# A change to a kernel

A Trainium2 kernel in raw Bass. Each change is traced through the code before it is run; then its result is given, and at the end why.

## The inputs

The reference program's inputs, by name, type and shape:

~~~text
x: float32 [32, 32, 512]
cond_128: float32 [32, 128]
fside_S_0: float32 [32]
L0_cond_weight: float32 [32, 8, 9]
L0_cond_c_weight: float32 [32, 128]
L0_ffn_w_gate: float32 [8, 170, 64]
L0_ffn_w_up: float32 [8, 170, 64]
L0_ffn_w_down: float32 [8, 64, 170]
L1_cond_W0: float32 [128, 128]
L1_cond_b0: float32 [128]
L1_cond_W1: float32 [128, 128]
L1_cond_b1: float32 [128]
L1_cond_W2: float32 [128, 8]
L1_cond_b2: float32 [8]
L1_cond_weight: float32 [8, 32, 32, 1]
L1_cond_bias_k: float32 [8, 32]
L1_ffn_gate_w: float32 [32, 512]
L1_ffn_expert_w: float32 [32, 512, 512]
L1_ffn_expert_b: float32 [32, 512]
~~~

## The kernel

This version passes the check below. Parts that the changes do not touch are left out, as marked.

~~~python
import concourse.bass as bass
from concourse import mybir
from contextlib import ExitStack
F32 = mybir.dt.float32
F32R = mybir.dt.float32r
BF16 = mybir.dt.bfloat16
I32 = mybir.dt.int32
U32 = mybir.dt.uint32
ALU = mybir.AluOpType
ACT = mybir.ActivationFunctionType
AX = mybir.AxisListType
P = 128
NB, CH, D = 32, 32, 512
TOK = NB * CH
NT = TOK // P
# ... lines 16 to 19 left out
OCT = 8
IN8, HID8, OUT8 = D // OCT, 170, D // OCT
OB = P // OCT
HC = -(-HID8 // OB)
HALF = TOK // 2
TPH = NT // 2
BW = HC * IN8
KC = 8
E = 32
DC = D // P
U = 8
NW = 2 * U
# ... lines 32 to 50 stand in the diff
    "nets": (("cond", NB), ("cwt", CH), ("w0", P), ("w1", P), ("w2", KC), ("b01", 2), ("rows", CH + KC)),
    "mix": (("perm", OCT * P // 2), ("wrep", CH * KC), ("bkr", KC)),
    "kept": (("cbf", CB_W // 2), ("gwt", DC * E), ("rec", NT * 2 * 4)),
}
NETS, MIX, KEPT = (sum(w for _, w in GROUPS[g]) for g in ("nets", "mix", "kept"))
def split(ap, group):
    out, at = [], 0
    for _, w in GROUPS[group]:
# ... lines 59 to 61 left out
def build_adaln_ffn(nc, a):
    ctx = ExitStack()
    with ctx:
# ... lines 65 to 67 left out
        r_tab = dram("r_tab", (2 * TOK, D), F32)
        r_tab_v = r_tab.rearrange("(p j k) d -> p j k d", j=NT, k=2)
        slots = dram("slots", ((CHUNKS + 1) * P * E, 4), I32)
        slots_v = slots.rearrange("(c p e) w -> c p e w", p=P, e=E)
# ... lines 72 to 77 left out
        def put(name, shape, dt, at):
            return nc.alloc_sbuf_tensor_at(name, shape, dt, offset=at)
        def own(name, shape, dt):
            n = 4 if dt != BF16 else 2
            for s in shape[1:]:
                n *= s
            return put(name, shape, dt, region(n))
        class Cursor:
            def __init__(self, at, size):
                self.at, self.end = at, at + size
            def put(self, name, shape, dt):
                n = 4 if dt != BF16 else 2
                for s in shape[1:]:
                    n *= s
                t = put(name, shape, dt, self.at)
                self.at += -(-n // 32) * 32
                assert self.at <= self.end, name
                return t
        MB = R * HC * P * 4
        YB = R * TOK * 4
# ... lines 98 to 135 left out
        prod = sw.put("prod", [P, CH, KC], F32)
        aggt = sw.put("aggt", [P, CH], F32)
        convt = put("convt", [P, 2, R, P], F32, r_yr)
        ex = Cursor(r_w, EARLY * DC * D * 4 + 2 * MB + 2 * YB + 2 * HC * HALF * 4 + HC * D * 4)
        wbuf = ex.put("wbuf", [P, NW, DC, D], F32)
# ... lines 141 to 147 stand in the diff
        cbf, gwt, rec = split(kept[:], "kept")
        cbf = cbf.bitcast(BF16)
        gwt = gwt.rearrange("p (c e) -> p c e", e=E)
# ... lines 151 to 158 stand in the diff
        attx = own("attx", [P, NT, KC], F32)
        aggb = own("aggb", [P, NT], F32)
        wsc = own("wsc", [P, 3], F32)
        thr = own("thr", [P, 3], F32)
        nthr = own("nthr", [P, 3], F32)
# ... lines 164 to 166 left out
        ix = own("ix", [P, 8], U32)
        oh = own("oh", [P, 2, E], F32)
        gap_th = own("gap_th", [P, 2], F32)
        gap, th = gap_th[:, 0:1], gap_th[:, 1:2]
        comb = own("comb", [P, NT, E], F32)
# ... lines 172 to 183 stand in the diff
        PG, PU = bank[2:4], bank[5:7]
        PD = (bank[4], bank[7])
        G, UU, DN = bank[0:2], bank[2:4], bank[5:7]
        BY, BT = bank[4], bank[7]
        EBB = (DN[0], G[1], UU[1], DN[1])
        XT, RS = bank[0:2], bank[2:4]
# ... lines 190 to 193 left out
        def sem(name):
            return ctx.enter_context(nc.semaphore(name))
        wc_in, cf_in, nets_in, mix_in, sel_in, kept_in, eb_in = (
            sem(s) for s in ("wc_in", "cf_in", "nets_in", "mix_in", "sel_in", "kept_in", "eb_in"))
        base_in = [sem(f"base_in{m}") for m in range(3)]
        XPG = (0, 1, 2, 4, 8)
# ... lines 200 to 206 stand in the diff
        att_mm, att_max, att_exp, att_done = (sem(s) for s in ("att_mm", "att_max", "att_exp", "att_done"))
        attx_mm, attx_done, mix_done = (sem(s) for s in ("attx_mm", "attx_done", "mix_done"))
        asum_done, scale_mm, thr_done, tern_done = (sem(s) for s in ("asum_done", "scale_mm", "thr_done", "tern_done"))
        pg_mm, pg_done, pu_mm, pu_done, pd_mm, pd_done = (sem(s) for s in ("pg_mm", "pg_done", "pu_mm", "pu_done", "pd_mm", "pd_done"))
        conv_mm, convt_done, y0hi_done, y0lo_done = (sem(s) for s in ("conv_mm", "convt_done", "y0hi_done", "y0lo_done"))
        g_mm, u_mm, silu_done, h_done, hhi_done, hlo_done = (sem(s) for s in ("g_mm", "u_mm", "silu_done", "h_done", "hhi_done", "hlo_done"))
        d_mm, acc_done = sem("d_mm"), sem("acc_done")
        y_mm, y_done, yt_mm, yt_done, lg_mm = (sem(s) for s in ("y_mm", "y_done", "yt_mm", "yt_done", "lg_mm"))
        y_stored = [sem(f"y_stored{i}") for i in range(2)]
        gap_done, th_done, choice_done, pos_mm, slots_done, combt_done, eb_mm, acc2_done = (
            sem(s) for s in ("gap_done", "th_done", "choice_done", "pos_mm", "slots_done", "combt_done", "eb_mm", "acc2_done"))
        recs_out = sem("recs_out")
# ... lines 219 to 236 stand in the diff
        def batches_by(i):
            return min(len(BATCHES), (i + 1) * len(BATCHES) // (TABLES - 1))
# ... lines 239 to 241 left out
        def _(sp):
# ... lines 243 to 250 left out
            sp.dma_start(kept[:], a["kept"]).then_inc(kept_in, 16)
            sp.dma_start(eb[:], a["eb"]).then_inc(eb_in, 16)
# ... lines 253 to 316 stand in the diff
        @block.gpsimd
        def _(pool):
            for g in range(NT):
                pool.wait_ge(y0hi_done, g + 1)
                nc.gpsimd.tensor_tensor(y0lo[:, :, P * g:P * (g + 1)], convt[:, g % 2], y0hi[:, :, P * g:P * (g + 1)].bitcast(F32), ALU.subtract).then_inc(y0lo_done, 1)
# ... lines 322 to 332 stand in the diff
                                            in_=rec[:, j, k], in_offset=None).then_inc(recs_out, 16)
# ... lines 334 to 372 stand in the diff
            act.dma_start(cf[:], a["cf"]).then_inc(cf_in, 16)
            for m in range(3):
# ... lines 375 to 377 left out
                nc.scalar.activation(mag[:], base[:, m], ACT.Abs, accum_out=asum[:, m:m + 1]).then_inc(asum_done, 1)
            for hm, bcol, h, hd in ((h1_mm, 0, h1, h1_done), (h2_mm, 1, h2, h2_done)):
                act.wait_ge(hm, 1)
                nc.scalar.activation(h[:], BY[:, NB * bcol:NB * (bcol + 1)], ACT.Gelu, bias=b01[:, bcol:bcol + 1]).then_inc(hd, 1)
                if bcol == 0:
                    act.wait_ge(cb_mm, 1)
                    for h_ in range(2):
                        nc.scalar.activation(cb[:].rearrange("p n c -> p (n c)")[:, 512 * h_:512 * (h_ + 1)], CBB[h_][:], ACT.Copy).then_inc(cb_done, 1)
            def conv_hi(g):
                act.wait_ge(convt_done, g + 1)
                nc.scalar.activation(y0hi[:, :, P * g:P * (g + 1)], convt[:, g % 2], ACT.Copy).then_inc(y0hi_done, 1)
# ... lines 389 to 394 left out
            def down_table(k):
                act.wait_ge(pd_mm, k + 1)
# ... lines 397 to 434 left out
            def combt_evac(half):
# ... lines 436 to 438 left out
                nc.scalar.activation(combT[:, TPH * half:TPH * (half + 1)].rearrange("e j t -> e (j t)"),
                                     (G[1], BY)[half][0:E, :], ACT.Copy).then_inc(combt_done, 1)
            def weight_tanh(j):
                act.wait_ge(gap_done, j + 1)
                nc.scalar.activation(th, gap, ACT.Tanh, scale=0.5).then_inc(th_done, 1)
            act.wait_ge(tern_done, 3)
            for half in range(2):
# ... lines 446 to 466 left out
                if half == 0:
                    weight_tanh(TPH - 2)
            combt_evac(0)
            weight_tanh(NT - 2)
            y_evac(NT - 1)
# ... lines 472 to 494 stand in the diff
            act.wait_ge(out_done, 16 * NT)
        @block.vector
        def _(dve):
            chain = [0]
            def link(*results):
                for ins in results:
                    chain[0] += 1
                    ins.then_inc(dve_chain, 1)
                dve.wait_ge(dve_chain, chain[0])
            dve.wait_ge(cf_in, 16)
            dve.wait_ge(ctx_mm, 1)
            nc.vector.tensor_tensor(diag[:], BT[0:NB, 0:CH].unsqueeze(1).to_broadcast([NB, NB, CH]),
                                    ident[0:NB, 0:NB].unsqueeze(2).to_broadcast([NB, NB, CH]), ALU.mult).then_inc(diag_done, 1)
            def scales(m0, m1):
                dve.wait_ge(scale_mm, min(m0 + 1, 2))
                link(nc.vector.tensor_scalar(wsc[:, m0:m1], BT[:, 32 + m0:32 + m1], 1.0 / (OCT * HID8 * IN8), None, ALU.mult))
                nc.vector.engine_nop().then_inc(thr_done, 1)
                link(nc.vector.tensor_scalar(thr[:, m0:m1], wsc[:, m0:m1], 0.5, None, ALU.mult),
                     nc.vector.tensor_scalar(nthr[:, m0:m1], wsc[:, m0:m1], -0.5, None, ALU.mult))
            def quantize(m):
                link(nc.vector.tensor_scalar(low[:], base[:, m], nthr[:, m:m + 1], None, ALU.is_lt))
                nc.vector.scalar_tensor_tensor(tern[:, m], base[:, m], thr[:, m:m + 1], low[:], ALU.is_gt, ALU.subtract).then_inc(tern_done, 1)
# ... lines 517 to 567 left out
            def hidden(n):
# ... lines 569 to 573 left out
                nc.vector.tensor_tensor(htmp[:, n % 2], UU[n % 2][:], stmp[:, n % 2], ALU.mult).then_inc(h_done, 1)
            def hid_lo(n):
                dve.wait_ge(hhi_done, n + 1)
                nc.vector.tensor_tensor(hlo[:, n % HC], htmp[:, n % 2], hhi[:, n % HC].bitcast(F32), ALU.subtract).then_inc(hlo_done, 1)
            def acc_evac(j):
                if j == 0:
                    dve.wait_ge(acc_in, 16)
                dve.wait_ge(d_mm, j + 1)
                nc.vector.scalar_tensor_tensor(acc[:, j], DN[j % 2][:], sud[:, 0:1], acc[:, j], ALU.mult, ALU.add).then_inc(acc_done, 1)
            def choose(j):
                dve.wait_ge(lg_mm, j + 1)
                link(nc.vector.max(mx[:], logit_bank(j)[:, 0:E]))
                nc.vector.tensor_tensor(gap, mx[:, 0:1], mx[:, 1:2], ALU.subtract).then_inc(gap_done, 1)
# ... lines 587 to 589 left out
                nc.vector.tensor_tensor(amat[:, j], oh[:, 0], oh[:, 1], ALU.add).then_inc(amat_done, 1)
            def weigh(j):
# ... lines 592 to 594 left out
                nc.vector.scalar_tensor_tensor(comb[:, j], oh[:, 1], rec[:, j, 1, 2:3].bitcast(F32), comb[:, j], ALU.mult, ALU.add).then_inc(choice_done, 1)
            def place(j):
                dve.wait_ge(pos_mm, j + 1)
                link(nc.vector.scalar_tensor_tensor(lg[:], position_bank(j)[:, E:2 * E], float(E), iota, ALU.mult, ALU.add))
                for k in range(2):
                    link(nc.vector.scalar_tensor_tensor(junk[:], iota, ix[:, k:k + 1], lg[:], ALU.is_equal, ALU.mult, accum_out=sidf[:, k:k + 1]))
                nc.vector.tensor_copy(sid[:, j], sidf[:]).then_inc(slots_done, 1)
                dve.wait_ge(slots_done, j + 1)
# ... lines 603 to 608 stand in the diff
                    n = half * HC + c
                    hidden(n)
# ... lines 611 to 614 left out
                    if half == 1:
# ... lines 616 to 618 left out
                            choose(TPH - 1)
                        if c == 6:
# ... lines 621 to 627 stand in the diff
                        choose(j - 2)
                        weigh(j - 2)
# ... lines 630 to 636 left out
            weigh(NT - 2)
            place(NT - 2)
# ... lines 639 to 710 stand in the diff
                nc.vector.tensor_tensor(acc[:, j], acc[:, j], parts[:, j, 1], ALU.add).then_inc(sum_done, 1)
        @block.tensor
        def _(pe):
            mm = nc.tensor.matmul
# ... lines 715 to 723 left out
            def table(k, m, banks, made, used):
# ... lines 725 to 729 left out
                v.then_inc(made, 1)
# ... lines 731 to 735 left out
            mm(BT[0:NB, 0:CH], ones[0:1, 0:NB], rows[0:1, 0:CH], start=False, stop=True).then_inc(ctx_mm, 1)
            mm(BY[:, 0:NB], w0s, cond, start=True, stop=True).then_inc(h1_mm, 1)
            for b in range(1, NPT):
                conv(0, b)
            def scale(m0, m1):
# ... lines 741 to 777 left out
            def hidden(n, half):
# ... lines 779 to 784 left out
                for banks, tab, used, made in ((G, mg, silu_done, g_mm), (UU, mu, h_done, u_mm)):
# ... lines 786 to 791 left out
                    v.then_inc(made, 1)
            def y(j):
# ... lines 794 to 796 left out
                mm(BY[:], bd[:, j], acc[:, j], start=True, stop=True).then_inc(y_mm, 1)
            def yt(j):
# ... lines 799 to 804 left out
            def logits(j):
# ... lines 806 to 813 left out
            def positions(j):
# ... lines 815 to 817 left out
                for t in range(j):
                    mm(position_bank(j)[:, E:2 * E], cbf[:, B_ONE:B_ONE + P], amat[:, t], start=(t == 0), stop=False)
                mm(position_bank(j)[:, E:2 * E], cbf[:, B_UP:B_UP + P], amat[:, j], start=(j == 0), stop=True).then_inc(pos_mm, 1)
            def bias(j):
                if j >= TPH:
# ... lines 823 to 829 stand in the diff
                        **({6: (positions, j - 2)} if t >= 2 else {})}
            def weights_across(half):
                pe.wait_ge(choice_done, (half + 1) * TPH)
                if half == 1:
# ... lines 834 to 837 left out
            def down(j):
                half, t = divmod(j, TPH)
                if j >= 2:
# ... lines 841 to 846 stand in the diff
                for c in range(HC):
                    if t == 0:
                        pe.wait_ge(hhi_done, half * HC + c + 1)
                        pe.wait_ge(hlo_done, half * HC + c + 1)
                    for part, h in enumerate((hhi, hlo)):
                        v = mm(DN[j % 2][:], h[:, c, P * t:P * (t + 1)], md[:, c], start=(c == 0 and part == 0), stop=(c == HC - 1 and part == 1))
                    if c == HC - 1:
                        v.then_inc(d_mm, 1)
# ... lines 855 to 857 left out
            for half in range(2):
# ... lines 859 to 870 left out
                pe.wait_ge(pd_done, OCT)
# ... lines 872 to 881 left out
            positions(NT - 1)
            weights_across(1)
            for j in range(2, TPH):
                bias(j)
# ... lines 886 to 943 stand in the diff
    x = i["x"]
    out = {}
    xp = np.zeros((R, CH, NB, QW), f)
# ... lines 947 to 990 left out
    S = np.zeros((OCT, OCT, OCT), f)
    S[0, 0, 0] = 1
    for n in range(1, OCT):
        S[0, n, n] = S[n, 0, n] = 1
        S[n, n, 0] = -1
# ... lines 996 to 1006 left out
    cf = np.zeros((P, CF_W), f)
    cf[:, C_ID:C_ID + P] = np.eye(P)
    cf[:, C_IO:C_IO + E] = np.arange(E)
    cf[:, C_MK:C_MK + NPT] = np.arange(P)[:, None] // CH == np.arange(NPT)
# ... lines 1011 to 1016 stand in the diff
    o["cbf"] = bf16_bits(cb)
    rec = np.zeros((P, NT, 2, 4), np.int32)
    tok = np.arange(TOK).reshape(NT, P).T
# ... lines 1020 to 1040 left out
~~~

## The check

Each version is built for the chip and then run in the instruction-level simulator with its race detector on. The run must end, and the outputs must be finite and agree with the reference within bounds. A version can fail by a data race, a semaphore race, a deadlock, NaN or inf, wrong values, a read of memory that it has not written, or a refusal by the build. The simulator fills memory that was never written with NaN and refuses most reads of bytes that still belong to an earlier tile.

## Change 1, to the kernel above

~~~diff
--- before.py
+++ after.py
@@ -32,19 +32,34 @@
 EARLY, MIDDLE = 3, 12
 LAG = 5
 XU = 2
-G0 = E // U
-PACE = 12
 CHUNKS = TOK // P
-XMAX = 16
-assert PACE >= U and G0 % 2 == 0 and 2 * TOK // P <= XMAX
+XMAX = 32
+assert 2 * TOK // P + E // 2 <= XMAX
 PADROW = 1 << 20
+NA, NQ, QUAD, PAIR = 16, 4, P // 4, P // 2
+FULL_A, EXTRA, FULL_B, PAIRS, QUADS = NQ, 1, NA - NQ, 4, 2
+TS = FULL_A + EXTRA + FULL_B + PAIRS + QUADS
+FIRST_B = FULL_A + EXTRA + FULL_B
+assert NA + 2 * PAIRS + 4 * QUADS == E and NA <= NW
+BIG = float(1 << 20)
+def groups(t):
+    if t == FULL_A:
+        return [(QUAD * q, QUAD, q, 1) for q in range(NQ)]
+    if t < FIRST_B:
+        return [(0, P, t - (t > FULL_A), 0)]
+    if t < FIRST_B + PAIRS:
+        return [(PAIR * q, PAIR, 2 * (t - FIRST_B) + q, 0) for q in range(2)]
+    return [(QUAD * q, QUAD, 2 * PAIRS + 4 * (t - FIRST_B - PAIRS) + q, 0) for q in range(4)]
+def released(b):
+    return max(t for t in range(FIRST_B) if any(g[2] == b for g in groups(t))) + 1
 C_ID = 0
 C_IO = C_ID + P
 C_MK = C_IO + E
 C_TRI = C_MK + NPT
 C_THR = C_TRI + E
 C_ONE = C_THR + CHUNKS
-CF_W = C_ONE + P
+C_PC = C_ONE + P
+CF_W = C_PC + 1
 B_UP, B_ONE = 0, P
 CB_W = 2 * P
 GROUPS = {
@@ -141,7 +156,15 @@
         yg = [ex.put(f"yg{i}", [P, D], F32) for i in range(U)]
         xT = [ex.put(f"xT{i}", [P, DC, P], F32) for i in range(2)]
         res = [ex.put(f"res{i}", [P, D], F32) for i in range(U)]
-        recs = ex.put("recs", [P, E + XU, 4], I32)
+        recs = ex.put("recs", [P, TS + XU, 4], I32)
+        counts = ex.put("counts", [E, 4], F32)
+        cnt, incl, excl, cap = (counts[:, i:i + 1] for i in range(4))
+        more = ex.put("more", [E, 1], F32)
+        before = ex.put("before", [E, XMAX], F32)
+        inside = ex.put("inside", [E, XMAX], F32)
+        lst = ex.put("lst", [1, 4 * XMAX + 1], F32)
+        todo = ex.put("todo", [1, 2 * XMAX + 1], I32)
+        order_b = ex.put("order_b", [1, E - NA], I32)
         parts = put("parts", [P, NT, 2, D], F32, r_w)
         cf = own("cf", [P, CF_W], F32)
         kept = own("kept", [P, KEPT], F32)
@@ -151,8 +174,6 @@
         rec = rec.bitcast(I32).rearrange("p (j k w) -> p j k w", k=2, w=4)
         eb = own("eb", [E, D], F32)
         bd = own("bd", [P, NT, P], F32)
-        src = own("src", [P, U], I32)
-        dst = own("dst", [P, U, 2], I32)
         amat = own("amat", [P, NT, E], BF16)
         att = own("att", [NB, KC], F32)
         sm = own("sm", [NB, 4], F32)
@@ -172,12 +193,14 @@
         junk = own("junk", [P, E], F32)
         sidf = own("sidf", [P, 2], F32)
         sid = own("sid", [P, NT, 2], I32)
-        counts = own("counts", [E, 2], F32)
-        cnt, incl = counts[:, 0:1], counts[:, 1:2]
-        more = own("more", [E, 1], F32)
-        before = own("before", [E, XMAX], F32)
-        lst = own("lst", [1, 2 * XMAX + 1 + XMAX], F32)
-        todo = own("todo", [1, 2 * XMAX + 1], I32)
+        keys = own("keys", [E, E], F32)
+        keyc = own("keyc", [E, 1], F32)
+        ranks = own("ranks", [E, 3], F32)
+        rank_a, rank_b, is_a = (ranks[:, i:i + 1] for i in range(3))
+        at_rank = own("at_rank", [E, E], F32)
+        below = own("below", [E, E], F32)
+        taken = own("taken", [E, E], F32)
+        order_a = own("order_a", [1, NA], I32)
         bank = [ctx.enter_context(nc.psum_tensor(f"bank{i}", [P, 512], F32)) for i in range(8)]
         CONV = bank[0:2]
         CBB = bank[2:4]
@@ -200,7 +223,7 @@
         xp_in = [sem(f"xp_in{g}") for g in range(len(XPG) - 1)]
         acc_in = sem("acc_in")
         pads_in = sem("pads_in")
-        w_in = [sem(f"w_in{u}") for u in range(U)]
+        w_in = [sem(f"w_in{b}") for b in range(NW)]
         dve_chain = sem("dve_chain")
         ctx_mm, diag_done, cb_mm, cb_done = (sem(s) for s in ("ctx_mm", "diag_done", "cb_mm", "cb_done"))
         h1_mm, h1_done, h2_mm, h2_done = (sem(s) for s in ("h1_mm", "h1_done", "h2_mm", "h2_done"))
@@ -219,18 +242,24 @@
         combt_mm, amat_done = sem("combt_mm"), sem("amat_done")
         cnt_mm, more_done, incl_mm, before_done, list_mm, todo_done = (
             sem(s) for s in ("cnt_mm", "more_done", "incl_mm", "before_done", "list_mm", "todo_done"))
-        recs_in, src_ready, dst_ready = sem("recs_in"), sem("src_ready"), sem("dst_ready")
+        RECS = (1, 2, FULL_A + EXTRA, FIRST_B, FIRST_B + PAIRS, TS)
+        recs_in = [sem(f"recs_in{g}") for g in range(len(RECS))]
+        hist_a_mm, rank_a_done, order_a_mm, order_a_done = (sem(s) for s in ("hist_a_mm", "rank_a_done", "order_a_mm", "order_a_done"))
+        rank_b_done, order_b_mm, order_b_done = (sem(s) for s in ("rank_b_done", "order_b_mm", "order_b_done"))
         further_in = [sem(f"further_in{u}") for u in range(XU)]
         yg_in = [sem(f"yg_in{b}") for b in range(U)]
         res_out = [sem(f"res_out{b}") for b in range(U)]
         part_in = [sem(f"part_in{j}") for j in range(NT)]
-        yg_zero, pool_steps = sem("yg_zero"), sem("pool_steps")
+        pool_steps = sem("pool_steps")
         xt_mm, xt_done, r_mm, res_done = (sem(s) for s in ("xt_mm", "xt_done", "r_mm", "res_done"))
         sum_done, out_done = sem("sum_done"), sem("out_done")
         ident = cf[:, C_ID:C_ID + P]
         iota = cf[:, C_IO:C_IO + E]
         bmask = cf[:, C_MK:C_MK + NPT]
         ones = cf[:, C_ONE:C_ONE + P]
+        def recs_group(t):
+            g = next(i for i, end in enumerate(RECS) if t < end)
+            return recs_in[g], 16 * sum(len(groups(i)) for i in range(RECS[g - 1] if g else 0, RECS[g]))
         block = ctx.enter_context(nc.Block())
         TABLES = 2 * OCT
         BATCHES = [(g, b) for g in range(2, NT) for b in range(NPT)]
@@ -253,64 +282,64 @@
             sp.dma_start(acc[:], a["x"].rearrange("(j p) d -> p j d", p=P)).then_inc(acc_in, 16)
             sp.dma_start(slots.rearrange("(c p e) w -> p c (e w)", p=P, e=E),
                          a["pads"].unsqueeze(1).to_broadcast([P, CHUNKS + 1, 4 * E])).then_inc(pads_in, 16)
-            def load_w(e, b, u):
-                sp.dma_start(wbuf[:, bass.ds(b, 1)].rearrange("p a c d -> p a (c d)"),
-                             a["w"][bass.ds(e, 1)].rearrange("a p c d -> p a (c d)")).then_inc(w_in[u], 16)
-            sp.wait_ge(pd_mm, OCT)
-            sp.wait_ge(mix_done, NT)
-            for t in range(EARLY):
-                load_w(t, t, t % U)
+            def load_w(e, b):
+                sp.dma_start(wbuf[:, b], a["w"][bass.ds(e, 1)].rearrange("a p c d -> p (a c) d")).then_inc(w_in[b], 16)
+            def chosen_a(r):
+                return sp.value_load(order_a[0:1, r:r + 1], min_val=0, max_val=E - 1)
+            def chosen_b(r):
+                return sp.value_load(order_b[0:1, r:r + 1], min_val=0, max_val=E - 1)
             def store_y(j):
                 sp.wait_ge(y_done, j + 1)
                 sp.dma_start(y_tab[P * j:P * (j + 1)], yv[:, j % 2]).then_inc(y_stored[j % 2], 16)
             for j in range(NT):
                 if j == TPH:
+                    sp.wait_ge(pd_mm, OCT)
+                    sp.wait_ge(mix_done, NT)
+                    sp.wait_ge(order_a_done, 1)
+                    for r in range(EARLY):
+                        load_w(chosen_a(r), r)
                     sp.wait_ge(u_mm, 2 * HC)
                     sp.wait_ge(g_mm, 2 * HC)
                 if TPH <= j < NT - 1:
-                    for t in range(EARLY, MIDDLE):
-                        if (t - EARLY) * (TPH - 1) // (MIDDLE - EARLY) == j - TPH:
-                            if t >= U:
-                                sp.wait_ge(w_in[t % U], 16)
-                            load_w(t, t, t % U)
+                    for r in range(EARLY, MIDDLE):
+                        if (r - EARLY) * (TPH - 1) // (MIDDLE - EARLY) == j - TPH:
+                            load_w(chosen_a(r), r)
                 store_y(j)
+            def load_recs(t, e, p0, w, c):
+                sp.dma_start(recs[p0:p0 + w, t], slots_v[c, 0:w, bass.ds(e, 1)].rearrange("p e w -> p (e w)")).then_inc(recs_group(t)[0], 16)
+            sp.wait_ge(d_mm, NT)
             sp.wait_ge(recs_out, 2 * NT * 16)
-            sp.dma_start(recs[:, 0:E], slots_v[0]).then_inc(recs_in, 16)
+            for t in range(FIRST_B):
+                for p0, w, r, c in groups(t):
+                    load_recs(t, chosen_a(r), p0, w, c)
             sp.wait_ge(yg_in[0], 16)
-            for t in range(MIDDLE, NW):
-                sp.wait_ge(r_mm, t - MIDDLE + 1)
-                sp.wait_ge(w_in[t % U], 16)
-                load_w(t, t, t % U)
+            for r in range(MIDDLE, NA):
+                load_w(chosen_a(r), r)
+            sp.wait_ge(order_b_done, 1)
+            for t in range(FIRST_B, TS):
+                for p0, w, r, c in groups(t):
+                    e = chosen_b(r)
+                    load_recs(t, e, p0, w, c)
+            for r in range(E - NA):
+                e = chosen_b(r)
+                sp.wait_ge(w_in[r], 16)
+                sp.wait_ge(r_mm, released(r))
+                load_w(e, r)
             def load_further(e, c, u):
-                sp.dma_start(recs[:, E + u], slots_v[bass.ds(c, 1), :, bass.ds(e, 1), :].rearrange("c p e w -> (c p) (e w)")).then_inc(further_in[u], 16)
+                sp.dma_start(recs[:, TS + u], slots_v[bass.ds(c, 1), :, bass.ds(e, 1), :].rearrange("c p e w -> (c p) (e w)")).then_inc(further_in[u], 16)
             sp.wait_ge(todo_done, 1)
-            bodies = sp.value_load(todo[0:1, 2 * XMAX:2 * XMAX + 1], min_val=0, max_val=XMAX // XU - 1)
-            further = []
-            for u in range(XU):
-                e = sp.value_load(todo[0:1, u:u + 1], min_val=0, max_val=E - 1)
-                c = sp.value_load(todo[0:1, XMAX + u:XMAX + u + 1], min_val=0, max_val=CHUNKS)
-                load_further(e, c, u)
-                further.append(e)
-            with sp.Fori(1, G0 - 1) as g:
-                for u in range(U):
-                    sp.wait_ge(r_mm, g * PACE + (u * PACE // U - PACE // 2))
-                    sp.wait_ge(w_in[u], g * 16 + 16)
-                    load_w(g * U + (U + u), (g + 1) % 2 * U + u, u)
-            for u in range(XU):
-                sp.wait_ge(r_mm, (G0 - 1) * PACE + u * PACE // U - PACE // 2)
-                sp.wait_ge(w_in[u], 16 * G0)
-                load_w(further[u], u, u)
+            bodies = sp.value_load(todo[0:1, 2 * XMAX:2 * XMAX + 1], min_val=0, max_val=XMAX // XU)
             with sp.If(bodies > 0):
                 with sp.Fori(1, bodies + 1) as g:
                     for u in range(XU):
-                        e = sp.value_load(todo[0:1, bass.ds(g * XU + u, 1)], min_val=0, max_val=E - 1)
-                        c = sp.value_load(todo[0:1, bass.ds(g * XU + (u + XMAX), 1)], min_val=0, max_val=CHUNKS)
-                        sp.wait_ge(dst_ready, g * XU + (E + u - XU + 1))
+                        e = sp.value_load(todo[0:1, bass.ds(g * XU + (u - XU), 1)], min_val=0, max_val=E - 1)
+                        c = sp.value_load(todo[0:1, bass.ds(g * XU + (u + XMAX - XU), 1)], min_val=0, max_val=CHUNKS)
+                        sp.wait_ge(res_out[u], g * 16 + 16 * (len(range(u, TS, U)) - 1))
                         load_further(e, c, u)
-                        sp.wait_ge(r_mm, g * XU + (E + u - XU + 1))
-                        load_w(e, u, u)
+                        sp.wait_ge(r_mm, g * XU + (TS + u - 2 * XU + 1))
+                        load_w(e, u)
             for b in range(U):
-                static = len(range(b, E + XU, U))
+                static = len(range(b, TS, U))
                 sp.wait_ge(res_out[b], bodies * 16 + 16 * static if b < XU else 16 * static)
             for j in range(NT):
                 sp.dma_start(parts[:, j], r_tab_v[:, j]).then_inc(part_in[j], 16)
@@ -322,11 +351,6 @@
             pool.wait_ge(pads_in, 16)
             pool.wait_ge(kept_in, 16)
             for j in range(NT):
-                if j == NT - 2:
-                    pool.wait_ge(d_mm, NT)
-                    for b in range(U):
-                        nc.gpsimd.memset(yg[b][:], 0.0).then_inc(yg_zero, 1)
-                    pool.wait_ge(yg_zero, U)
                 pool.wait_ge(slots_done, j + 1)
                 for k in range(2):
                     pool.indirect_dma_start(out=slots, out_offset=bass.IndirectOffsetOnAxis(ap=sid[:, j, k:k + 1], axis=0),
@@ -334,39 +358,38 @@
             for i in range(2):
                 pool.wait_ge(y_stored[i], NT // 2 * 16)
             last_token, last_row = pool.to_reg(TOK - 1), pool.to_reg(2 * TOK - 1)
-            def gather(t, b):
-                pool.wait_ge(src_ready, t + 1)
+            def gather(n, b, slot):
                 pool.sem_inc(pool_steps, 1)
                 pool.indirect_dma_start(out=yg[b][:], out_offset=None, in_=y_tab,
-                                        in_offset=bass.IndirectOffsetOnAxis(ap=src[:, b:b + 1].bitcast(U32), axis=0),
+                                        in_offset=bass.IndirectOffsetOnAxis(ap=recs[:, slot, 0:1].bitcast(U32), axis=0),
                                         bounds_check=last_token, oob_is_err=False).then_inc(yg_in[b], 16)
-            def scatter(t, b):
+            def scatter(t, b, slot):
                 pool.wait_ge(res_done, t + 1)
                 pool.sem_inc(pool_steps, 1)
-                pool.indirect_dma_start(out=r_tab, out_offset=bass.IndirectOffsetOnAxis(ap=dst[:, b, 0:1].bitcast(U32), axis=0),
+                pool.indirect_dma_start(out=r_tab, out_offset=bass.IndirectOffsetOnAxis(ap=recs[:, slot, 1:2].bitcast(U32), axis=0),
                                         in_=res[b][:], in_offset=None,
                                         bounds_check=last_row, oob_is_err=False).then_inc(res_out[b], 16)
-            for t in range(U):
-                gather(t, t)
+            pool.wait_ge(d_mm, NT)
+            for t in range(TS):
+                landed, count = recs_group(t)
+                pool.wait_ge(landed, count)
+                if t >= U:
+                    pool.wait_ge(xt_mm, t - U + 1)
+                gather(t, t % U, t)
                 if t >= LAG:
-                    scatter(t - LAG, t - LAG)
-            with pool.Fori(1, G0) as g:
-                for u in range(U):
-                    gather(g * U + u, u)
-                    scatter(g * U + (u - LAG), (u - LAG) % U)
-            for u in range(XU):
-                gather(E + u, u)
-                scatter(E + u - LAG, (u - LAG) % U)
-            for t in range(E + XU - LAG, E + XU):
-                scatter(t, t % U)
+                    scatter(t - LAG, (t - LAG) % U, t - LAG)
+            for t in range(TS - LAG, TS):
+                scatter(t, t % U, t)
             pool.wait_ge(todo_done, 1)
-            bodies = pool.value_load(todo[0:1, 2 * XMAX:2 * XMAX + 1], min_val=0, max_val=XMAX // XU - 1)
+            bodies = pool.value_load(todo[0:1, 2 * XMAX:2 * XMAX + 1], min_val=0, max_val=XMAX // XU)
             with pool.If(bodies > 0):
                 with pool.Fori(1, bodies + 1) as g:
                     for u in range(XU):
-                        gather(g * XU + (E + u), u)
+                        pool.wait_ge(further_in[u], g * 16)
+                        pool.wait_ge(xt_mm, g * XU + (TS + u - 2 * XU + 1))
+                        gather(g, u, TS + u)
                     for u in range(XU):
-                        scatter(g * XU + (E + u), u)
+                        scatter(g * XU + (TS + u - XU), u, TS + u)
         @block.scalar
         def _(act):
             act.dma_start(nets[:], a["nets"]).then_inc(nets_in, 16)
@@ -472,23 +495,23 @@
             yt_evac(NT - 1)
             weight_tanh(NT - 1)
             combt_evac(1)
-            def evac(t, b):
-                act.wait_ge(dst_ready, t + 1)
+            def evac(t, b, slot, bank_):
                 act.wait_ge(r_mm, t + 1)
-                nc.scalar.activation(res[b][:], RS[b % 2][:], ACT.Copy, scale=dst[:, b, 1:2].bitcast(F32)).then_inc(res_done, 1)
-            for t in range(U):
-                evac(t, t)
-            with act.Fori(1, G0) as g:
-                for u in range(U):
-                    evac(g * U + u, u)
-            for u in range(XU):
-                evac(E + u, u)
+                nc.scalar.activation(res[b][:], bank_[:], ACT.Copy, scale=recs[:, slot, 2:3].bitcast(F32)).then_inc(res_done, 1)
+            for t in range(TS):
+                landed, count = recs_group(t)
+                act.wait_ge(landed, count)
+                if t >= U:
+                    act.wait_ge(res_out[t % U], 16 * (t // U))
+                evac(t, t % U, t, RS[t % 2])
             act.wait_ge(todo_done, 1)
-            bodies = act.value_load(todo[0:1, 2 * XMAX:2 * XMAX + 1], min_val=0, max_val=XMAX // XU - 1)
+            bodies = act.value_load(todo[0:1, 2 * XMAX:2 * XMAX + 1], min_val=0, max_val=XMAX // XU)
             with act.If(bodies > 0):
                 with act.Fori(1, bodies + 1) as g:
                     for u in range(XU):
-                        evac(g * XU + (E + u), u)
+                        act.wait_ge(further_in[u], g * 16)
+                        act.wait_ge(res_out[u], g * 16 + 16 * (len(range(u, TS, U)) - 1))
+                        evac(g * XU + (TS + u - XU), u, TS + u, RS[(TS + u) % 2])
             for j in range(NT):
                 act.wait_ge(sum_done, j + 1)
                 act.dma_start(a["out"][P * j:P * (j + 1)], acc[:, j]).then_inc(out_done, 16)
@@ -603,6 +626,22 @@
             def add_bias(j):
                 dve.wait_ge(eb_mm, j + 1)
                 nc.vector.tensor_tensor(acc[:, j], acc[:, j], EBB[j % TPH][:], ALU.add).then_inc(acc2_done, 1)
+            def key(hist):
+                link(nc.vector.scalar_tensor_tensor(keys[:], hist, float(E), iota[0:E], ALU.mult, ALU.subtract))
+            def rank(into):
+                link(nc.vector.scalar_tensor_tensor(junk[0:E], keys[:], 1.0, ident[0:E, 0:E], ALU.mult, ALU.mult, accum_out=keyc[:]))
+                link(nc.vector.tensor_scalar(junk[0:E], keys[:], keyc[:], 0.0, ALU.is_gt, ALU.add, accum_out=into))
+            def rank_first():
+                dve.wait_ge(hist_a_mm, 1)
+                key(DN[1][0:E, 0:E])
+                rank(rank_a)
+                nc.vector.tensor_scalar(at_rank[:], iota[0:E], rank_a, None, ALU.is_equal).then_inc(rank_a_done, 1)
+                nc.vector.tensor_scalar(below[:], keys[:], keyc[:], None, ALU.is_lt).then_inc(rank_a_done, 1)
+            def order_first():
+                dve.wait_ge(order_a_mm, 1)
+                nc.vector.tensor_scalar(taken[:], DN[1][0:E, 3 * E:4 * E], float(NA), BIG, ALU.is_lt, ALU.mult).then_inc(dve_chain, 1)
+                chain[0] += 1
+                nc.vector.tensor_copy(order_a[:], DN[1][0:1, 2 * E:2 * E + NA]).then_inc(order_a_done, 1)
             dve.wait_ge(kept_in, 16)
             for half in range(2):
                 for c in range(HC):
@@ -621,7 +660,11 @@
                             weigh(TPH - 1)
                         if c == 8:
                             place(TPH - 1)
+                        if c == 9:
+                            rank_first()
                 hid_lo(half * HC + HC - 1)
+                if half == 1:
+                    order_first()
                 for t in range(TPH):
                     j = half * TPH + t
                     if t >= 2:
@@ -639,72 +682,65 @@
             choose(NT - 1)
             weigh(NT - 1)
             place(NT - 1)
-            for j in range(TPH):
+            for j in range(NT):
                 add_bias(j)
-            dve.wait_ge(recs_in, 16)
-            nc.vector.tensor_copy(src[:], recs[:, 0:U, 0]).then_inc(src_ready, U)
-            nc.vector.tensor_copy(dst[:], recs[:, 0:U, 1:3]).then_inc(dst_ready, U)
-            for j in range(TPH, NT):
-                add_bias(j)
-            def xt_evac(i, u, first=False):
+            def xt_evac(i, half_):
                 dve.wait_ge(xt_mm, i + 1)
-                if not first:
+                if not isinstance(i, int) or i >= 2:
                     dve.wait_ge(r_mm, i - 1)
-                nc.vector.tensor_copy(xT[u % 2][:].rearrange("p c t -> p (c t)"), XT[u % 2][:]).then_inc(xt_done, 1)
-            def take_src(r, u):
-                nc.vector.tensor_copy(src[:, u:u + 1], recs[:, bass.ds(r, 1), 0]).then_inc(src_ready, 1)
-            def take_dst(r, u, scattered=None):
-                if scattered is not None:
-                    dve.wait_ge(res_out[u], scattered)
-                nc.vector.tensor_copy(dst[:, u], recs[:, bass.ds(r, 1), 1:3].rearrange("p a w -> p (a w)")).then_inc(dst_ready, 1)
-            xt_evac(0, 0, True)
-            take_src(U, 0)
-            xt_evac(1, 1, True)
-            take_src(U + 1, 1)
+                nc.vector.tensor_copy(xT[half_][:].rearrange("p c t -> p (c t)"), XT[half_][:]).then_inc(xt_done, 1)
+            xt_evac(0, 0)
+            xt_evac(1, 1)
             dve.wait_ge(cnt_mm, 1)
-            link(nc.vector.tensor_copy(cnt, BY[0:E, 0:1]))
-            nc.vector.tensor_scalar(junk[0:E, 0:8], cf[0:E, C_THR:C_THR + 8], cnt, 0.0, ALU.is_lt, ALU.add, accum_out=more[:]).then_inc(more_done, 1)
+            link(nc.vector.scalar_tensor_tensor(junk[0:E], BY[0:E, 0:E], 1.0, ident[0:E, 0:E], ALU.mult, ALU.mult, accum_out=cnt))
+            key(BY[0:E, 0:E])
+            link(nc.vector.tensor_tensor(keys[:], keys[:], taken[:], ALU.subtract))
+            rank(rank_b)
+            nc.vector.tensor_scalar(at_rank[:], iota[0:E], rank_b, None, ALU.is_equal).then_inc(rank_b_done, 1)
+            xt_evac(2, 0)
+            dve.wait_ge(order_b_mm, 1)
+            nc.vector.tensor_copy(order_b[:], BY[0:1, 2 * E:2 * E + E - NA]).then_inc(order_b_done, 1)
+            link(nc.vector.tensor_scalar(is_a, rank_a, float(NA), None, ALU.is_lt))
+            link(nc.vector.tensor_scalar(cap, rank_a, float(NQ), float(QUAD), ALU.is_lt, ALU.mult))
+            link(nc.vector.scalar_tensor_tensor(cap, is_a, float(P - QUAD), cap, ALU.mult, ALU.add))
+            link(nc.vector.tensor_scalar(excl, rank_b, float(2 * PAIRS), float(PAIR - QUAD), ALU.is_lt, ALU.mult))
+            link(nc.vector.tensor_tensor(cap, cap, excl, ALU.add))
+            link(nc.vector.tensor_scalar(cap, cap, float(QUAD), None, ALU.add))
+            link(nc.vector.tensor_scalar(junk[0:E, 0:8], cf[0:E, C_THR:C_THR + 8], cnt, 0.0, ALU.is_lt, ALU.add, accum_out=more[:]))
+            link(nc.vector.tensor_tensor(more[:], more[:], is_a, ALU.subtract))
+            link(nc.vector.tensor_tensor(cap, cap, cnt, ALU.is_lt))
+            link(nc.vector.scalar_tensor_tensor(more[:], more[:], 1.0, cap, ALU.add, ALU.mult))
+            nc.vector.engine_nop().then_inc(more_done, 1)
+            xt_evac(3, 1)
             dve.wait_ge(incl_mm, 1)
-            link(nc.vector.tensor_copy(incl, BY[0:E, 0:1]))
-            nc.vector.tensor_scalar(before[:], iota[0:E, 0:XMAX], incl, None, ALU.is_ge).then_inc(before_done, 1)
+            link(nc.vector.tensor_copy(incl, BY[0:E, 4 * E:4 * E + 1]))
+            link(nc.vector.tensor_tensor(excl, incl, more[:], ALU.subtract),
+                 nc.vector.tensor_scalar(before[:], iota[0:E, 0:XMAX], incl, None, ALU.is_ge))
+            link(nc.vector.scalar_tensor_tensor(inside[:], iota[0:E, 0:XMAX], excl, before[:], ALU.is_ge, ALU.subtract))
+            nc.vector.engine_nop().then_inc(before_done, 1)
+            xt_evac(4, 0)
             dve.wait_ge(list_mm, 1)
-            ends = lst[:, 2 * XMAX + 1:]
-            link(nc.vector.tensor_copy(lst[:, 0:2 * XMAX + 1], BY[0:1, 0:2 * XMAX + 1]))
+            ends = lst[:, 3 * XMAX + 1:]
+            link(nc.vector.tensor_copy(lst[:, 0:3 * XMAX + 1], BY[0:1, 5 * E:5 * E + 3 * XMAX + 1]))
             link(nc.vector.tensor_scalar(ends, lst[:, 0:XMAX], float(E), None, ALU.is_ge))
             link(nc.vector.tensor_tensor(lst[:, 0:XMAX], lst[:, 0:XMAX], ends, ALU.subtract))
-            link(nc.vector.scalar_tensor_tensor(lst[:, XMAX:2 * XMAX], iota[0:1, 0:XMAX], 1.0, lst[:, XMAX:2 * XMAX], ALU.add, ALU.subtract))
+            link(nc.vector.tensor_tensor(lst[:, XMAX:2 * XMAX], iota[0:1, 0:XMAX], lst[:, XMAX:2 * XMAX], ALU.subtract))
+            link(nc.vector.tensor_tensor(lst[:, XMAX:2 * XMAX], lst[:, XMAX:2 * XMAX], lst[:, 2 * XMAX:3 * XMAX], ALU.add))
             link(nc.vector.scalar_tensor_tensor(junk[0:1, 0:XMAX], ends, float(CHUNKS), lst[:, XMAX:2 * XMAX], ALU.mult, ALU.max))
-            link(nc.vector.tensor_copy(lst[:, XMAX:2 * XMAX], junk[0:1, 0:XMAX]))
-            link(nc.vector.tensor_scalar(junk[0:1, 0:XMAX // XU - 1], cf[0:1, C_IO + XU:C_IO + XMAX:XU], lst[:, 2 * XMAX:2 * XMAX + 1], 0.0, ALU.is_lt, ALU.add,
+            link(nc.vector.tensor_scalar(lst[:, XMAX:2 * XMAX], junk[0:1, 0:XMAX], float(CHUNKS), None, ALU.min))
+            link(nc.vector.tensor_scalar(junk[0:1, 0:XMAX // XU], cf[0:1, C_IO:C_IO + XMAX:XU], lst[:, 3 * XMAX:3 * XMAX + 1], 0.0, ALU.is_lt, ALU.add,
                                          accum_out=lg[0:1, 0:1]))
             nc.vector.tensor_copy(todo[:, 2 * XMAX:2 * XMAX + 1], lg[0:1, 0:1]).then_inc(dve_chain, 1)
             chain[0] += 1
             link(nc.vector.tensor_copy(todo[:, 0:2 * XMAX], lst[:, 0:2 * XMAX]))
             nc.vector.engine_nop().then_inc(todo_done, 1)
-            for t in range(2, U):
-                xt_evac(t, t)
-                take_src(U + t, t)
-            with dve.Fori(1, G0 - 1) as g:
-                for u in range(U):
-                    xt_evac(g * U + u, u)
-                    take_src(g * U + (U + u), u)
-                    take_dst(g * U + u, u, g * 16)
-            for t in range(E - U, E + XU):
-                u = t % U
-                xt_evac(t, u)
-                if t + U < E + XU:
-                    dve.wait_ge(further_in[u], 16)
-                    take_src(t + U, u)
-                take_dst(t, u, 16 * (t // U))
-            bodies = dve.value_load(todo[0:1, 2 * XMAX:2 * XMAX + 1], min_val=0, max_val=XMAX // XU - 1)
+            for t in range(5, TS):
+                xt_evac(t, t % 2)
+            bodies = dve.value_load(todo[0:1, 2 * XMAX:2 * XMAX + 1], min_val=0, max_val=XMAX // XU)
             with dve.If(bodies > 0):
                 with dve.Fori(1, bodies + 1) as g:
                     for u in range(XU):
-                        dve.wait_ge(further_in[u], g * 16 + 16)
-                        take_src(E + u, u)
-                    for u in range(XU):
-                        xt_evac(g * XU + (E + u), u)
-                        take_dst(E + u, u, g * 16 + 16 * (E // U))
+                        xt_evac(g * XU + (TS + u - XU), (TS + u) % 2)
             for j in range(NT):
                 dve.wait_ge(part_in[j], 16)
                 link(nc.vector.tensor_tensor(acc[:, j], acc[:, j], parts[:, j, 0], ALU.add))
@@ -823,7 +859,17 @@
                     pe.wait_ge(acc2_done, j - TPH + 1)
                 mm(EBB[j % TPH][:], combT[:, j], eb[:], start=True, stop=True).then_inc(eb_mm, 1)
             L = TPH - 1
-            beside_hidden = {0: (y, L), 1: (positions, L - 1), 2: (yt, L), 4: (logits, L), 7: (positions, L)}
+            def hist(out, tiles, made):
+                for t in range(tiles):
+                    v = mm(out, cbf[:, B_ONE:B_ONE + E], amat[:, t], start=(t == 0), stop=(t == tiles - 1))
+                v.then_inc(made, 1)
+            def hist_first(j):
+                hist(DN[1][0:E, 0:E], TPH, hist_a_mm)
+            def order_first(j):
+                pe.wait_ge(rank_a_done, 2)
+                mm(DN[1][0:1, 2 * E:3 * E], cf[0:E, C_PC:C_PC + 1], at_rank[:], start=True, stop=True)
+                mm(DN[1][0:E, 3 * E:4 * E], ones[0:E, 0:E], below[:], start=True, stop=True).then_inc(order_a_mm, 1)
+            beside_hidden = {0: (y, L), 1: (positions, L - 1), 2: (yt, L), 4: (logits, L), 7: (positions, L), 8: (hist_first, L), 10: (order_first, L)}
             def beside_down(j):
                 t = j % TPH
                 return {**({1: (y, j - 1), 4: (yt, j - 1), 8: (logits, j - 1)} if t >= 1 else {}),
@@ -841,6 +887,8 @@
                     pe.wait_ge(acc_done, j - 1)
                 if j == TPH:
                     pe.wait_ge(slots_done, TPH)
+                if j == TPH + 1:
+                    pe.wait_ge(order_a_done, 1)
                 steps = beside_down(j)
                 if j == NT - 1:
                     steps[HC - 2] = (weights_across, 0)
@@ -886,58 +934,58 @@
             pe.wait_ge(combt_done, 2)
             for j in range(TPH, NT):
                 bias(j)
-            def transposes(t, n, b, first=False):
+            def transposes(t, n, b, half_):
                 pe.wait_ge(yg_in[b], n * 16)
-                if not first:
+                if not isinstance(t, int) or t >= 2:
                     pe.wait_ge(xt_done, t - 1)
                 for c in range(DC):
-                    v = nc.tensor.transpose(XT[b % 2][:, P * c:P * (c + 1)], yg[b][:, P * c:P * (c + 1)], ident)
+                    v = nc.tensor.transpose(XT[half_][:, P * c:P * (c + 1)], yg[b][:, P * c:P * (c + 1)], ident)
                 v.then_inc(xt_mm, 1)
-            def product(t, n, b, u, first=False):
+            def product(t, half_, parts_):
                 pe.wait_ge(xt_done, t + 1)
-                pe.wait_ge(w_in[u], n * 16)
-                if not first:
+                if not isinstance(t, int) or t >= 2:
                     pe.wait_ge(res_done, t - 1)
                 for c in range(DC):
-                    v = mm(RS[u % 2][:], xT[u % 2][:, c], wbuf[:, bass.ds(b, 1), c].rearrange("p a d -> p (a d)"), start=(c == 0), stop=(c == DC - 1))
+                    for p0, w, b, _ in parts_:
+                        v = mm(RS[half_][p0:p0 + w], xT[half_][:, c, p0:p0 + w], wbuf[:, b, c], start=(c == 0), stop=(c == DC - 1))
                 v.then_inc(r_mm, 1)
-            transposes(0, 1, 0, True)
+            def static_product(t):
+                for _, _, b, _ in groups(t):
+                    pe.wait_ge(w_in[b], 16 if t < FIRST_B else 32)
+                product(t, t % 2, groups(t))
+            transposes(0, 1, 0, 0)
             pe.wait_ge(acc2_done, NT)
-            for j in range(NT):
-                v = mm(BY[0:E, 0:1], amat[:, j], cbf[:, B_ONE:B_ONE + 1], start=(j == 0), stop=(j == NT - 1))
-            v.then_inc(cnt_mm, 1)
-            transposes(1, 1, 1, True)
-            product(0, 1, 0, 0, True)
+            hist(BY[0:E, 0:E], NT, cnt_mm)
+            transposes(1, 1, 1, 1)
+            static_product(0)
+            transposes(2, 1, 2, 0)
+            pe.wait_ge(rank_b_done, 1)
+            mm(BY[0:1, 2 * E:3 * E], cf[0:E, C_PC:C_PC + 1], at_rank[:], start=True, stop=True).then_inc(order_b_mm, 1)
+            static_product(1)
+            transposes(3, 1, 3, 1)
+            pe.wait_ge(order_b_done, 1)
             pe.wait_ge(more_done, 1)
-            mm(BY[0:E, 0:1], cf[0:E, C_TRI:C_TRI + E], more[:], start=True, stop=True).then_inc(incl_mm, 1)
+            mm(BY[0:E, 4 * E:4 * E + 1], cf[0:E, C_TRI:C_TRI + E], more[:], start=True, stop=True).then_inc(incl_mm, 1)
+            static_product(2)
+            transposes(4, 1, 4, 0)
             pe.wait_ge(before_done, 1)
-            mm(BY[0:1, 0:XMAX], ones[0:E, 0:1], before[:], start=True, stop=True)
-            mm(BY[0:1, XMAX:2 * XMAX], more[:], before[:], start=True, stop=True)
-            mm(BY[0:1, 2 * XMAX:2 * XMAX + 1], more[:], ones[0:E, 0:1], start=True, stop=True).then_inc(list_mm, 1)
-            for t in range(2, U):
-                transposes(t, 1, t)
-                product(t - 1, 1, t - 1, t - 1, t - 1 < 2)
-            transposes(U, 2, 0)
-            product(U - 1, 1, U - 1, U - 1)
-            with pe.Fori(1, G0) as g:
-                for u in range(U):
-                    if u < U - 1:
-                        transposes(g * U + (u + 1), g + 1, u + 1)
-                    else:
-                        transposes(g * U + U, g + 2, 0)
-                    product(g * U + u, g + 1, g % 2 * U + u, u)
-            for u in range(XU):
-                if u < XU - 1:
-                    transposes(E + u + 1, G0 + 1, u + 1)
-                product(E + u, G0 + 1, u, u)
+            for i, (left, right) in enumerate(((ones[0:E, 0:1], before[:]), (more[:], before[:]), (is_a, inside[:]), (more[:], ones[0:E, 0:1]))):
+                v = mm(BY[0:1, 5 * E + XMAX * i:5 * E + XMAX * i + (XMAX if i < 3 else 1)], left, right, start=True, stop=True)
+            v.then_inc(list_mm, 1)
+            static_product(3)
+            for t in range(5, TS):
+                transposes(t, t // U + 1, t % U, t % 2)
+                static_product(t - 1)
+            static_product(TS - 1)
             pe.wait_ge(todo_done, 1)
-            bodies = pe.value_load(todo[0:1, 2 * XMAX:2 * XMAX + 1], min_val=0, max_val=XMAX // XU - 1)
+            bodies = pe.value_load(todo[0:1, 2 * XMAX:2 * XMAX + 1], min_val=0, max_val=XMAX // XU)
             with pe.If(bodies > 0):
                 with pe.Fori(1, bodies + 1) as g:
                     for u in range(XU):
-                        transposes(g * XU + (E + u), g + (G0 + 1), u)
+                        transposes(g * XU + (TS + u - XU), g + len(range(u, TS, U)), u, (TS + u) % 2)
                     for u in range(XU):
-                        product(g * XU + (E + u), g + (G0 + 1), u, u)
+                        pe.wait_ge(w_in[u], g * 16 + 32)
+                        product(g * XU + (TS + u - XU), (TS + u) % 2, [(0, P, u, 0)])
 def layouts(i):
     import numpy as np
     f = np.float32
@@ -1011,6 +1059,7 @@
     cf[0:E, C_TRI:C_TRI + E] = np.triu(np.ones((E, E)))
     cf[:, C_THR:C_THR + 8] = np.append(np.arange(1, CHUNKS) * P, 2 * TOK)
     cf[:, C_ONE:C_ONE + P] = 1
+    cf[:, C_PC] = np.arange(P)
     out["cf"] = cf
     cb = np.ones((P, CB_W), f)
     cb[:, B_UP:B_UP + P] = np.triu(np.ones((P, P)), 1)
~~~

### Trace

1. Hunks in order.
 - Constants: U=8, NA=16, NQ=4, QUAD=32, PAIR=64, FULL_A=4, EXTRA=1, FULL_B=12, FIRST_B=17, TS=23, XMAX=32, plus a `C_PC` column in `cf`.
 - Allocation: `recs` shrinks to TS+XU; `counts`, `more`, `before`, `lst`, `todo` move into `ex`, which also gains `inside`, `order_b`; `src`, `dst` go; `keys`, `at_rank`, `below`, `taken`, `order_a` and others come.
 - Semaphores: 16 `w_in`, grouped `recs_in`, rank and order semaphores; `yg_zero`, `src_ready`, `dst_ready` go.
 - SP, Pool, ACT, DVE, PE: the expert loop becomes 23 static tiles, weights loaded in order of count, then a dynamic tail.
 - DVE and PE: ranking in DN[1] (bank 6) and BY (bank 4).

2. Constants. `groups`: t=0..3 are ranks 0..3; t=4 is four 32-row pieces of chunk 1; t=5..16 give ranks 4..15; t=17..20 hold pairs of B ranks 0..7; t=21,22 hold four each of 8..15. 16+8+8=32=E. `2 * TOK // P + E // 2` is 16+16=32, allowed by XMAX. `RECS` is (1,2,5,17,21,23); group 2 has 1+1+4 DMAs, count 96. One full-total wait per semaphore is sound, since the Trainium skill's DMA page says only the full increment means landed.

3. Space in `ex`. R is left out; R=4 is consistent with IN8/OB=64/16. The cursor then has 24576+45056+32768+45056+22528=169984 bytes. Used: wbuf 131072, yg 16384, xT 4096, res 16384 (167936), recs 25·16=400 padded to 416 (168352), counts and more 64 (168416), before and inside 256 (168672), lst 129·4 padded to 544 (169216), todo 288 (169504), order_b 64 (169568). It fits. In `own`, roughly 600 bytes leave and as much returns.

4. Does the moved scratch overwrite live bytes? By the size order it lies in the tail, where the down tables probably live. SP gained `sp.wait_ge(d_mm, NT)` before `recs`; Pool has it before gathers. DVE writes `cnt` only after `cnt_mm`, which PE issues after all down products. Closed.

5. First ranking. PE step 8 writes DN[1][0:32,0:32]; DVE at c=9 waits `hist_a_mm`; PE step 10 waits `rank_a_done` 2, after DVE's reads of the bank; DVE runs `order_first` after the last `hid_lo`. With HC=11, PE reaches step 10 without needing `order_first`. No cycle. Does `acc_evac(3)` still read DN[1] at step 8? Step 0 runs `y(3)`, which reads `acc[:, 3]`; its wait is left out. The position banks are also left out; the retained `slots_done, TPH` wait sits before the down tile on DN[0], consistent with DN[0] being the one still read.

6. Reuse of DN[1] by down(5): `if j == TPH + 1: pe.wait_ge(order_a_done, 1)`. The increment is on the `order_a` copy; `taken`, issued just before, also reads the bank and posts only to `dve_chain`. Is it covered? The skill's PSUM page calls the VectorE queue strict FIFO, and both are reads, so the later one's completion follows the earlier one's end. The DRAIN warning concerns a read-after-write, which is not present. This closes with some residual doubt.

7. Rank arithmetic. Key 32n−c is distinct and at most 65536; subtracting 2^20 stays exact in fp32. `below` summed over partitions gives each column its rank, so `taken` marks ranks under 16. `rank_b` gives the others 0..15. `C_PC` times `at_rank` yields the expert numbers. Second writes of `keys` and `at_rank` follow `order_a_mm`, after PE read the first `at_rank`. Each dependent DVE pair goes through `link`, or through `taken`'s chain count included in a later wait.

8. BY sequence. Histogram columns 0..31, order at 64..95, prefix at 128, lists at 160..256: all inside 512 columns. PE's writes wait for `rank_b_done`, then `order_b_done` and `more_done`, then `before_done`; each follows DVE's last read. A later `start=True` clears bits, not data, so finished groups remain.

9. Leftover work. Capacities are 160, 128, 64 and 32. For an A expert `more` is more−1+1, starting at chunk 1 through `is_a`·`inside`; for a B expert it is more+1 from chunk 0. Total 0 makes `bodies` 0; total 1 makes 1. Padding is clipped to chunk 8. `lst` is read in 0..96 after being written, and `ends` is 97..128. Correct.

10. Static pipeline, first trips: PE transposes(0), histogram, transposes(1), product(0), transposes(2), waits `rank_b_done`. DVE has only xt_evac 0 and 1 before that. Then xt_evac(2) needs `xt_mm` 3 and `r_mm` 1, both issued. xt_evac(3) needs 4 and 2, after DVE posts `more_done`; PE posts `xt_mm` 4 before waiting for it. Then xt_evac(4) needs 5 and 3, both before PE's `before_done` wait blocks. Middle t=8: Pool waits `xt_mm` 1; ACT waits `res_out[0]` 16, posted by scatter(0) issued at t=5. Last: scatters 18..22 follow the loop. No cycle.

11. Weights. `released(0)`=5, `released(4)`=6, `released(15)`=17. Each reload waits `w_in[r]` 16 and that `r_mm`, so tile 4's reuse of slots 0..3 is covered. Products from t=17 wait for 32. Tail body g=1 loads at `r_mm` 22 and 23, past tiles 17..20; PE waits 48. In body g=2, `r_mm` 24 is body 1's u=0.

12. Records now serve directly as indices and scales. The static slots are written once; ACT and Pool wait the group count. Tail slot: SP waits `res_out[u]` 48 at g=1 and 64 at g=2, the latter after the last scatter read it. Closed.

13. Split products: `RS[half_][p0:p0 + w]` starts at 0/64 or 0/32/64/96. The skill's TensorE page allows those column positions, and `first_mm` clears only the written quadrants, so the interleaved groups keep their sums. One increment on the last matmul is sound.

14. The removed `memset(yg[b][:], 0.0)`. If a pad's token index is past `last_token`, its row is skipped. Who wrote those bytes? `yg` is at 131072..147456, which step 3's order places in the hidden-layer buffers `hhi`/`hlo`, written in full by ACT and DVE. Stale rows would be finite, stay in their own token column through transpose and product, and be dropped by scatter if the row is PADROW. Pads' contents are left out. NaN would require unwritten bytes; a refusal for an earlier tile's bytes cannot be excluded.

15. SP now issues about 70 `value_load`s; whether the builder recycles registers cannot be read from the code. Order reads follow `order_a_done` and `order_b_done`.

16. No certain fault emerged. The riskiest new access is the transpose of `yg` rows a bounded gather may skip, closed by the earlier full writes of that region and the bounds check on scatter. Next are `taken` against down(5) and SP's registers. The forecast is that the version passes, with stale `yg` reads the main alternative.

Verdict before the run: it passes the check (chance of passing: 64 in 100).

### Result

The version passed the check. It also gave the right result on a Trainium2 chip.

## Why change 1 passed

A near version failed with a data race:

~~~text
PsumBankConflict: PSUM bank conflict (core 0): DVE READ(bank4) and the earlier PE WRITE(bank4) both use PSUM bank 4, partitions 0-31, and nothing orders them: the earlier instruction is PE instruction #842 and engine DVE is only synchronized with PE instructions through #841.
Prior Instruction I-3840 :  PE Matmult wait:S[more_done]>=1 out=[dt.float32@bank4_set+128:[[512, 32], [1, 1]]] in=[dt.float32@more_100_set:[[1, 32], [1, 1]], dt.float32@cf_107_set+164:[[333, 32], [1, 32]]] start_tensor_calc=True stop_tensor_calc=True tile_size=(32, 32) tile_position=(0, 0)  update:S[incl_mm]++1
[cut]
~~~

From that version to this one (the hunks that bear on the fault; 2 others are left out):

~~~diff
--- before.py
+++ after.py
@@ -337,5 +337,4 @@
                         sp.wait_ge(res_out[u], g * 16 + 16 * (len(range(u, TS, U)) - 1))
                         load_further(e, c, u)
-                        sp.wait_ge(w_in[u], g * 16 + 16)
                         sp.wait_ge(r_mm, g * XU + (TS + u - 2 * XU + 1))
                         load_w(e, u)
@@ -699,4 +698,7 @@
             rank(rank_b)
             nc.vector.tensor_scalar(at_rank[:], iota[0:E], rank_b, None, ALU.is_equal).then_inc(rank_b_done, 1)
+            xt_evac(2, 0)
+            dve.wait_ge(order_b_mm, 1)
+            nc.vector.tensor_copy(order_b[:], BY[0:1, 2 * E:2 * E + E - NA]).then_inc(order_b_done, 1)
             link(nc.vector.tensor_scalar(is_a, rank_a, float(NA), None, ALU.is_lt))
             link(nc.vector.tensor_scalar(cap, rank_a, float(NQ), float(QUAD), ALU.is_lt, ALU.mult))
@@ -710,6 +712,5 @@
             link(nc.vector.scalar_tensor_tensor(more[:], more[:], 1.0, cap, ALU.add, ALU.mult))
             nc.vector.engine_nop().then_inc(more_done, 1)
-            dve.wait_ge(order_b_mm, 1)
-            nc.vector.tensor_copy(order_b[:], BY[0:1, 2 * E:2 * E + E - NA]).then_inc(order_b_done, 1)
+            xt_evac(3, 1)
             dve.wait_ge(incl_mm, 1)
             link(nc.vector.tensor_copy(incl, BY[0:E, 4 * E:4 * E + 1]))
@@ -958,15 +959,20 @@
             transposes(1, 1, 1, 1)
             static_product(0)
+            transposes(2, 1, 2, 0)
             pe.wait_ge(rank_b_done, 1)
             mm(BY[0:1, 2 * E:3 * E], cf[0:E, C_PC:C_PC + 1], at_rank[:], start=True, stop=True).then_inc(order_b_mm, 1)
+            static_product(1)
+            transposes(3, 1, 3, 1)
+            pe.wait_ge(order_b_done, 1)
             pe.wait_ge(more_done, 1)
             mm(BY[0:E, 4 * E:4 * E + 1], cf[0:E, C_TRI:C_TRI + E], more[:], start=True, stop=True).then_inc(incl_mm, 1)
-            transposes(2, 1, 2, 0)
-            static_product(1)
+            static_product(2)
+            transposes(4, 1, 4, 0)
             pe.wait_ge(before_done, 1)
             for i, (left, right) in enumerate(((ones[0:E, 0:1], before[:]), (more[:], before[:]), (is_a, inside[:]), (more[:], ones[0:E, 0:1]))):
                 v = mm(BY[0:1, 5 * E + XMAX * i:5 * E + XMAX * i + (XMAX if i < 3 else 1)], left, right, start=True, stop=True)
             v.then_inc(list_mm, 1)
-            for t in range(3, TS):
+            static_product(3)
+            for t in range(5, TS):
                 transposes(t, t // U + 1, t % U, t % 2)
                 static_product(t - 1)
~~~

Bank 4 (`BY`) carries the count, the B order, the prefix and the list in turn, PE writing and DVE reading. Disjoint columns do not help: by the Trainium skill's PSUM page, two engines in one bank and quadrant at once collide. Each PE write therefore needs a wait that comes after DVE's previous read.

The near version lacked this once. DVE posted `more_done`, then waited for `order_b_mm` and copied `order_b` from `BY`. PE, after the `order_b_mm` matmul, waited only for `more_done` and wrote `BY[0:E, 4 * E:4 * E + 1]`. The message gives that matmul as #842, `wait:S[more_done]>=1`, with DVE synchronized only through #841, the order matmul printed just before it. The DVE reader is cut from the message; it must be the `order_b` copy, the only read of `BY` that DVE issues between its waits for `order_b_mm` and `incl_mm`.

In this version the copy stands before the `more_done` nop, and PE has `pe.wait_ge(order_b_done, 1)` before the prefix matmul. The new wait cannot block for ever: `transposes(2, 1, 2, 0)` and `static_product(0)` are issued before PE waits for `rank_b_done`, so `xt_evac(2, 0)` gets `xt_mm` 3 and `r_mm` 1.

The `w_in` wait dropped from SP's tail is covered by `r_mm`, since each product first waits for its weights.

The trace in hindsight. Step 8 decided it: it lists `rank_b_done`, then `order_b_done` and `more_done`, then `before_done`, each after DVE's last read of `BY`. Step 10 shows that the reordered evacuations do not deadlock. Step 16 ranked the stale `yg` rows above the bank 4 sequence, where the near version broke. Steps 3 and 4 rest on an inferred R and region order; steps 5 and 14 on left-out waits, layout and pad contents; step 15 leaves register use open. The pass settles, for the tested input, that the build accepts SP's loads, that the `yg` reads are not refused and that they bring no NaN into the outputs. The chip gave the right result as well. How many tail bodies ran is not printed.

To carry over. When one PSUM bank serves several PE-to-DVE exchanges in turn, check for every PE write that its wait is posted by or after DVE's last read of that bank in program order, even where the columns differ; an increment on a sequencer nop after the read does not count unless DVE has waited for that read or drained.
